# Relational graph convolution, normalisation, then two attention graph convolution layers

A Trainium2 kernel in raw Bass, and a series of changes to it. Each change is traced through the code, then its result is given.

`build` runs `prepare`, `message`, `first_norms` and two calls of `conv`, each with its own `nc.Block()` and its own semaphores, over 25 tiles of 125 nodes. `message` gathers edge records and relation rows by indirect DMA from the Pool queue, sums the rows with one-hot matmuls, and writes a table of log edge counts to `m["bias"]`. `first_norms` applies a dense layer and two normalisations to give `x`, and each `conv` computes two-head attention with that table as bias, a maximum per chunk and an `Exp`. Per-tile buffers come in pairs indexed by `par`, and counting semaphores order the engines; `pipeline_loop` drives a `step` function that handles tiles t, t - 1 and t - 2 together. Dependent Vector instructions go through `Steps`, which attaches an increment to an instruction and then waits for it on the same queue.

## The inputs

The reference program's inputs, by name, type and shape:

~~~text
x: float32 [3125, 128]
src: int32 [103125]
dst: int32 [103125]
edge_type_8: int32 [103125]
edge_weight: float32 [103125]
L0_gnn_V: float32 [4, 128, 128]
L0_gnn_w_comp: float32 [8, 4]
L0_gnn_loop_w: float32 [128, 128]
L0_gnn_bias: float32 [128]
L0_gnn_ffn_w: float32 [128, 128]
L0_gnn_ffn_b: float32 [128]
L0_gnn_ln_g: float32 [128]
L0_gnn_ln_b: float32 [128]
L1_gnn_Wq1: float32 [128, 128]
L1_gnn_bq1: float32 [128]
L1_gnn_Wk1: float32 [128, 128]
L1_gnn_bk1: float32 [128]
L1_gnn_Wv1: float32 [128, 128]
L1_gnn_bv1: float32 [128]
L1_gnn_Ws1: float32 [128, 128]
L1_gnn_bs1: float32 [128]
L1_gnn_Wq2: float32 [128, 128]
L1_gnn_bq2: float32 [128]
L1_gnn_Wk2: float32 [128, 128]
L1_gnn_bk2: float32 [128]
L1_gnn_Wv2: float32 [128, 128]
L1_gnn_bv2: float32 [128]
L1_gnn_Ws2: float32 [128, 128]
L1_gnn_bs2: float32 [128]
~~~

## The kernel

This version passes the check below. Parts that the changes do not touch are left out, as marked.

~~~python
from contextlib import ExitStack
import concourse.bass as bass
from concourse import mybir
F32 = mybir.dt.float32
BF16 = mybir.dt.bfloat16
I32 = mybir.dt.int32
U32 = mybir.dt.uint32
ALU = mybir.AluOpType
ACT = mybir.ActivationFunctionType
AX = mybir.AxisListType
NODES, EDGES, D = 3125, 103125, 128
RELS, BASES = 8, 4
HEADS, HD = 2, 64
T = 25
R = NODES // T
EC = EDGES // R
SLOTS = 64
COLS = 35
PAD = COLS * 128
PAIRS = 63
CW = 500
CH = 7
FIRST = 5
NEG = -1.0e30
FLOOR = -1.0e29
MAGIC = 12582912.0
def widths():
    return [min(CW, NODES - CW * j) for j in range(CH)]
class Steps:
    def __init__(self, eng, sem, done=0):
        self.eng, self.sem, self.done = eng, sem, done
    def __call__(self, ins):
        ins.then_inc(self.sem, 1)
        self.done = self.done + 1
        self.eng.wait_ge(self.sem, self.done)
def is_int(t):
    return isinstance(t, int)
def inside(t):
    return not is_int(t) or 0 <= t < T
def half(t, par):
    if is_int(t):
        return t // 2
    return (t - par) // 2
def wait(eng, sem, value):
    if not is_int(value) or value > 0:
        eng.wait_ge(sem, value)
def build(nc, a, out, stop_after=None):
    ctx = ExitStack()
    with ctx:
        ctx.enter_context(nc.allow_non_contiguous_dma(reason="small transposed rows"))
        def dram(name, shape, dt):
            return nc.dram_tensor(name, shape, dt, kind="Internal").ap()
        m = {
            "rel_table": dram("rel_table", (RELS * NODES, D), F32),
            "records": dram("records", (EDGES + PAD, 3), F32),
            "sources": dram("sources", (EDGES + PAD, 2), F32),
            "bias": dram("bias", (T, 128, NODES), F32),
        }
        kept = ExitStack()
        with kept:
            def sb(name, shape, dt):
                return kept.enter_context(nc.sbuf_tensor(name, shape, dt))
            m["x"] = sb("x_rows", [R, T, D], F32)
            m["xT"] = sb("xT", [128, NODES], F32)
            m["h"] = sb("h_rows", [R, T, D], F32)
            m["hT"] = sb("hT", [128, NODES], F32)
            m["eye"] = sb("eye", [128, 128], F32)
            m["ones"] = sb("ones", [128, 128], F32)
            m["starts"] = sb("starts", [128, T + 2], F32)
            m["flag"] = sb("flag", [1, 1], I32)
            m["iota"] = sb("iota", [128, 128], F32)
            m["ps"] = [kept.enter_context(nc.psum_tensor(f"ps{i}", [128, 512], F32)) for i in range(8)]
            prepare(nc, a, m)
            message(nc, a, m)
            first_norms(nc, a, m)
            if stop_after == "x1":
                dump(nc, m["x"], out)
                return
            conv(nc, a, m, 1, None)
            if stop_after == "h":
                dump(nc, m["h"], out)
                return
            conv(nc, a, m, 2, out)
def dump(nc, rows, out):
    with nc.semaphore("dumped") as s, nc.Block() as block:
        @block.sync
        def _(sp):
            sp.dma_start(out.rearrange("(t p) f -> p t f", p=R), rows[:, :, :]).then_inc(s, 16)
            sp.wait_ge(s, 16)
def prepare(nc, a, m):
    ctx = ExitStack()
    with ctx:
        def sb(name, shape, dt):
            return ctx.enter_context(nc.sbuf_tensor(name, shape, dt))
        def sem(name):
            return ctx.enter_context(nc.semaphore(name))
        x, xT, eye, ones, ps = m["x"], m["xT"], m["eye"], m["ones"], m["ps"]
        V = sb("V", [128, BASES, D], F32)
        comp = sb("comp", [128, RELS * BASES], F32)
        W = sb("W", [128, RELS, D], F32)
# ... lines 101 to 128 left out
        def _(sp):
            sp.dma_start(x[:, :, :], a["x"].rearrange("(t p) f -> p t f", p=R)).then_inc(x_in, 16)
            sp.dma_start(di[:, :], a["dst"].rearrange("(p n) -> p n", n=EC)).then_inc(e_in, 16)
            sp.dma_start(dn[0:R - 1, :], a["dst"].rearrange("(p n) -> p n", n=EC)[1:R, 0:SLOTS]).then_inc(e_in, 16)
            sp.dma_start(V[:, :, :], a["L0_gnn_V"].rearrange("b i o -> i b o")).then_inc(w_in, 16)
            sp.dma_start(comp[:, :], a["L0_gnn_w_comp"].rearrange("r b -> (r b)").partition_broadcast(128)).then_inc(w_in, 16)
            sp.dma_start(si[:, :], a["src"].rearrange("(p n) -> p n", n=EC)).then_inc(n_in, 16)
            sp.dma_start(ti[:, :], a["edge_type_8"].rearrange("(p n) -> p n", n=EC)).then_inc(n_in, 16)
# ... lines 137 to 145 left out
            for t in range(T):
                sp.wait_ge(rel_a, t + 1)
                sp.wait_ge(rel_v, t + 1)
                sp.dma_start(table[:, t], rows[:, t % 2]).then_inc(rel_out[t % 2], 16)
            sp.wait_ge(sent, 64)
            sp.wait_ge(rel_out[0], 16 * ((T + 1) // 2))
            sp.wait_ge(rel_out[1], 16 * (T // 2))
        @block.gpsimd
        def _(pool):
            nc.gpsimd.iota(m["iota"][:, :], pattern=[[1, 128]], base=0, channel_multiplier=0,
                           allow_small_or_imprecise_dtypes=True).then_inc(const, 1)
            nc.gpsimd.memset(ones[:, :], 1.0).then_inc(const, 1)
            pool.wait_ge(const, 2)
            nc.gpsimd.affine_select(out=eye[:, :], in_=ones[:, :], compare_op=ALU.is_equal, fill=0.0, base=0,
                                    pattern=[[-1, 128]], channel_multiplier=1).then_inc(const, 1)
        @block.tensor
        def _(pe):
            pe.wait_ge(x_in, 16)
            pe.wait_ge(const, 3)
            for n, (g, k) in enumerate(groups):
                if n >= 2:
# ... lines 167 to 183 left out
        def _(act):
            for n, (g, k) in enumerate(groups):
                act.wait_ge(xt_ps, n + 1)
                nc.scalar.copy(xT[:, g * R:(g + k) * R], ps[n % 2][:, 0:k * R]).then_inc(xt_ok, 1)
            for t in range(T):
                act.wait_ge(rel_ps, t + 1)
                if t >= 2:
                    act.wait_ge(rel_out[t % 2], 16 * (t // 2))
                nc.scalar.copy(rows[:, t % 2, 0:4, :], ps[4 + 2 * (t % 2)][0:R, :].rearrange("p (r f) -> p r f", f=D)).then_inc(rel_a, 1)
        @block.vector
        def _(v):
            then = Steps(v, dve)
            V_ = nc.vector
# ... lines 197 to 208 left out
            then(V_.tensor_tensor(junk[:, :], df[:, 0:EC], df[:, SLOTS:EC + SLOTS], ALU.is_equal))
            V_.tensor_reduce(count[:, T + 3:T + 4], junk[:, :], AX.X, ALU.add).then_inc(cnt_ok, 1)
            v.wait_ge(w_in, 32)
            for r in range(RELS):
                V_.tensor_scalar(W[:, r, :], V[:, 0, :], comp[:, BASES * r:BASES * r + 1], None, ALU.mult)
# ... lines 214 to 230 left out
            V_.tensor_copy(srcs[:, :, 1], cf[:, :])
            V_.scalar_tensor_tensor(srcs[:, :, 0], cf[:, :], -float(R), sf[:, :], ALU.mult, ALU.add).then_inc(src_ok, 1)
            v.wait_ge(cnt_ps, 1)
            V_.tensor_copy(m["starts"][:, :], ps[2][:, 0:T + 2])
# ... lines 235 to 241 left out
            for t in range(T):
                v.wait_ge(rel_ps, t + 1)
                if t >= 2:
                    v.wait_ge(rel_out[t % 2], 16 * (t // 2))
                V_.tensor_copy(rows[:, t % 2, 4:8, :], ps[5 + 2 * (t % 2)][0:R, :].rearrange("p (r f) -> p r f", f=D)).then_inc(rel_v, 1)
def message(nc, a, m):
    ctx = ExitStack()
    with ctx:
        def sb(name, shape, dt):
            return ctx.enter_context(nc.sbuf_tensor(name, shape, dt))
        def sem(name):
            return ctx.enter_context(nc.semaphore(name))
        h, xT, eye, ones, iota, starts, ps = (m[k] for k in ("h", "xT", "eye", "ones", "iota", "starts", "ps"))
        G = sb("gathered", [128, 2, COLS, D + 1], F32)
        A = sb("dst_onehot", [128, 2, COLS, R], F32)
# ... lines 257 to 268 left out
        loopw = sb("loop_w", [128, D + 1], F32)
        lbias = sb("loop_bias", [1, D + 1], F32)
        off = sb("unused", [64, 2, SLOTS], F32)
        codes = sb("codes", [128, 2, 2, SLOTS], F32)
        codesT = sb("codesT", [128, 2, 64], BF16)
        iob = sb("iota_b", [128, 128], BF16)
        L = sb("low_onehot", [128, PAIRS, R], BF16)
        H = sb("high_onehot", [128, PAIRS, 2 * T], BF16)
        CT = sb("countsT", [R, T, 2 * PAIRS], F32)
        bias = [sb(f"bias{i}", [128, NODES], F32) for i in range(2)]
        lns = [sb(f"ln{i}", [R, CW], F32) for i in range(2)]
        tiny = sb("tiny", [128, 1], F32)
        spare = sb("spare", [128, 1], F32)
        psA, psS, psC, psT, psK = ps[0:2], ps[2], ps[3:5], ps[5:7], ps[7]
        const, w_in, dve, gps = sem("m_const"), sem("m_w_in"), sem("dve_m"), sem("pool_m")
        at_ok, rel_ok, hot_ok, scaled = sem("at_ok"), sem("rel_ok"), sem("hot_ok"), sem("scaled")
        win_in = [sem("win_in0"), sem("win_in1")]
        g_in = [sem("g_in0"), sem("g_in1")]
        ell_in = [sem("ell_in0"), sem("ell_in1")]
        out_ok = [sem("bias_out0"), sem("bias_out1")]
        xt_ok, agg, deg_ok, st_ok, eidx_ok = sem("xt_ok_m"), sem("agg"), sem("deg_ok"), sem("st_ok"), sem("eidx_ok")
        codes_ok, codes_ps, lh_ok = sem("codes_ok"), sem("codes_ps"), sem("lh_ok")
        c_ps, c_ok, t_ps, ln_ok, masked, bias_ok = (sem("c_ps"), sem("c_ok"), sem("t_ps"), sem("ln_ok"), sem("masked"),
                                                    sem("bias_ok"))
        pairs = [min(10, PAIRS - 10 * j) for j in range(CH)]
        cw = widths()
        block = ctx.enter_context(nc.Block())
        @block.gpsimd
        def _(pool):
            nc.gpsimd.iota(lane[:, :], pattern=[[0, 1]], base=0, channel_multiplier=COLS,
                           allow_small_or_imprecise_dtypes=True).then_inc(gps, 1)
            nc.gpsimd.memset(tri[:, :, :], 1.0).then_inc(gps, 1)
            pool.wait_ge(gps, 2)
            for q in range(2):
                nc.gpsimd.affine_select(out=tri[:, q, :], in_=tri[:, q, :], compare_op=ALU.is_gt, fill=0.0,
                                        base=PAIRS * q, pattern=[[1, 64]], channel_multiplier=-1)
                nc.gpsimd.affine_select(out=tri[:, 2 + q, :], in_=tri[:, 2 + q, :], compare_op=ALU.is_equal, fill=0.0,
                                        base=PAIRS * q, pattern=[[1, 64]], channel_multiplier=-1).then_inc(gps, 1)
            pool.wait_ge(gps, 4)
            nc.gpsimd.memset(tri[:, 2, PAIRS:64], 0.0).then_inc(const, 1)
            settled = Steps(pool, gps, 4)
            def settle():
                pool.wait_ge(gps, settled.done)
                nc.gpsimd.tensor_tensor(spare[:, :], lane[:, :], lane[:, :], ALU.add).then_inc(gps, 1)
                settled.done = settled.done + 1
            def window(t, par):
                pool.wait_ge(at_ok, t + 1)
                if not is_int(t) or t >= 2:
                    pool.wait_ge(hot_ok, t - 1)
                    pool.wait_ge(scaled, t - 1)
                settle()
                nc.gpsimd.indirect_dma_start(out=win[par][:, :], out_offset=None, in_=m["records"],
                                             in_offset=bass.IndirectOffsetOnAxis(ap=widx[par][:, :], axis=0)).then_inc(win_in[par], 16)
            def step(t, par):
                settled.done = 4 + (1 + 2 * min(t, T) + max(0, t - 1) if is_int(t) else t * 3)
                if inside(t):
                    pool.wait_ge(rel_ok, t + 1)
                    if not is_int(t) or t >= 2:
                        pool.wait_ge(agg, t - 1)
                    settle()
                    for j in range(COLS):
                        nc.gpsimd.indirect_dma_start(out=G[:, par, j, 0:D], out_offset=None, in_=m["rel_table"],
                                                     in_offset=bass.IndirectOffsetOnAxis(ap=rel[par][:, j:j + 1], axis=0)).then_inc(g_in[par], 16)
                        if j == COLS // 2 and (not is_int(t) or t + 1 < T):
                            window(t + 1, 1 - par)
                u = t - 1
                if inside(u):
                    pool.wait_ge(eidx_ok, u + 1)
                    if not is_int(u) or u >= 2:
                        pool.wait_ge(codes_ok, u - 1)
                    settle()
                    for q in range(2):
                        nc.gpsimd.indirect_dma_start(out=ell[1 - par][:, q, :], out_offset=None, in_=m["sources"],
                                                     in_offset=bass.IndirectOffsetOnAxis(ap=eidx[1 - par][:, q:q + 1], axis=0)).then_inc(ell_in[1 - par], 16)
            pool.wait_ge(const, 2)
            window(0, 0)
            pipeline_loop(pool, step)
            pool.wait_ge(win_in[T % 2], 16 * ((T + 1) // 2))
        @block.sync
        def _(sp):
            sp.dma_start(loopw[:, 0:D], a["L0_gnn_loop_w"]).then_inc(w_in, 16)
            sp.dma_start(lbias[:, 0:D], a["L0_gnn_bias"].rearrange("(a n) -> a n", a=1)).then_inc(w_in, 16)
            sp.wait_ge(const, 2)
            def step(t, par):
                v = t - 2
                if inside(v):
                    sp.wait_ge(bias_ok, (v + 1) * CH)
                    sp.dma_start(m["bias"][bass.ds(v, 1), :, :].rearrange("a p n -> (a p) n"), bias[par][:, :]).then_inc(out_ok[par], 16)
            pipeline_loop(sp, step)
            sp.wait_ge(out_ok[0], 16 * ((T + 1) // 2))
            sp.wait_ge(out_ok[1], 16 * (T // 2))
        @block.vector
        def _(v_):
            V = nc.vector
# ... lines 363 to 369 left out
            V.tensor_copy(iob[:, :], iota[:, :])
            V.engine_nop().then_inc(const, 1)
            V.tensor_copy(nodes[:, :], iota[:, 0:R]).then_inc(dve, 1)
            v_.wait_ge(dve, 1)
            v_.wait_ge(const, 2)
            def window_at(t, par):
                V.tensor_tensor(widx[par][:, :], starts[:, bass.ds(t, 1)], lane[:, :], ALU.add).then_inc(at_ok, 1)
            def main(t, par, then):
                v_.wait_ge(win_in[par], (half(t, par) + 1) * 16)
# ... lines 379 to 390 left out
            def onehots(v, par, then):
# ... lines 392 to 398 left out
                V.tensor_tensor(codes[0:64, 1, 0, :], slot[:, 0, :, 1], off[:, 0, :], ALU.add)
                V.scalar_tensor_tensor(codes[0:64, 1, 1, :], slot[:, 1, :, 1], float(T), off[:, 1, :], ALU.add, ALU.add).then_inc(codes_ok, 1)
                v_.wait_ge(codes_ps, v + 1)
                wait(v_, lh_ok, v)
# ... lines 403 to 409 left out
            def sums(u, par, then):
# ... lines 411 to 419 left out
                V.tensor_copy(dab[par][:, :], psS[0:64, 2:4])
                V.tensor_scalar(eidx[par][:, :], psS[0:64, 0:2], start[:, :], None, ALU.add).then_inc(eidx_ok, 1)
            def bias_rows(v, par, then):
                if not is_int(v) or v >= 2:
                    v_.wait_ge(out_ok[par], half(v, par) * 16)
                for j in range(CH):
# ... lines 426 to 429 left out
                    v_.wait_ge(masked, n + 1)
                    V.tensor_tensor(row, row, lns[(par + j) % 2][:, 0:cw[j]], ALU.add).then_inc(bias_ok, 1)
            def step(t, par):
                base = 1 + min(t, T) + 2 * max(0, t - 2) if is_int(t) else 3 * t - 3
                then = Steps(v_, dve, base)
                if inside(t):
                    main(t, par, then)
                if inside(t - 2):
                    onehots(t - 2, par, then)
                if inside(t - 1):
                    sums(t - 1, 1 - par, then)
                if inside(t - 2):
                    bias_rows(t - 2, par, then)
# ... lines 443 to 446 left out
        def _(pe):
            pe.wait_ge(w_in, 32)
            pe.wait_ge(const, 2)
            def step(t, par):
                v, u = t - 2, t - 1
                if inside(v):
                    pe.wait_ge(codes_ok, v + 1)
                    for k in range(2):
                        last = nc.tensor.transpose(psK[:, 128 * k:128 * (k + 1)], codes[:, k].rearrange("p q s -> p (q s)"),
                                                   eye[:, :])
                    last.then_inc(codes_ps, 1)
                    pe.wait_ge(lh_ok, v + 1)
                    for j in range(CH):
                        if not is_int(v) or v * CH + j >= 2:
                            pe.wait_ge(c_ok, v * CH + j - 1)
                        for i in range(pairs[j]):
                            p = 10 * j + i
                            last = nc.tensor.matmul(psC[(par + j) % 2][0:R, 2 * T * i:2 * T * (i + 1)], L[:, p, :], H[:, p, :],
                                                    start=True, stop=True)
                        last.then_inc(c_ps, 1)
                if inside(u):
                    pe.wait_ge(deg_ok, u + 1)
                    for q in range(4):
                        last = nc.tensor.matmul(psS[0:64, q:q + 1], tri[0:R, q, :], deg[1 - par][:, :], start=True, stop=True)
                    last.then_inc(st_ok, 1)
                if inside(v):
                    pe.wait_ge(c_ok, v * CH + CH)
                    for j in range(CH):
                        if not is_int(v) or v * CH + j >= 2:
                            pe.wait_ge(ln_ok, v * CH + j - 1)
                            pe.wait_ge(masked, v * CH + j - 1)
                        for i in range(cw[j] // R):
                            last = nc.tensor.transpose(psT[(par + j) % 2][0:R, R * i:R * (i + 1)], CT[:, 4 * j + i, 0:R], eye[0:R, 0:R])
                        last.then_inc(t_ps, 1)
                if inside(t):
                    pe.wait_ge(xt_ok, t + 1)
                    if not is_int(t) or t >= 2:
                        pe.wait_ge(deg_ok, t - 1)
                    acc = psA[par][0:R, 0:D + 1]
                    nc.tensor.matmul(acc, xt[par][:, :], loopw[:, :], start=True, stop=False)
                    nc.tensor.matmul(acc, ones[0:1, 0:R], lbias[:, :], start=False, stop=False)
                    pe.wait_ge(hot_ok, t + 1)
                    pe.wait_ge(scaled, t + 1)
                    for j in range(COLS):
                        last = nc.tensor.matmul(acc, A[:, par, j, :], G[:, par, j, :], start=False, stop=(j == COLS - 1))
                    last.then_inc(agg, 1)
            pipeline_loop(pe, step)
        @block.scalar
        def _(act):
            def step(t, par):
                v = t - 2
                if inside(v):
                    if not is_int(v) or v >= 1:
                        act.wait_ge(t_ps, v * CH)
                    for j in range(CH):
                        act.wait_ge(c_ps, v * CH + j + 1)
                        k = pairs[j]
                        for q in range(2):
                            src = psC[(par + j) % 2][0:R, 0:2 * T * k].rearrange("p (i q c) -> p i q c", i=k, q=2)[:, :, q, :]
                            dst = CT[:, :, PAIRS * q + 10 * j:PAIRS * q + 10 * j + k].rearrange("p c i -> p i c")
                            last = nc.scalar.copy(dst, src)
                        last.then_inc(c_ok, 1)
                    for j in range(CH):
                        n = v * CH + j
                        act.wait_ge(t_ps, n + 1)
                        if not is_int(v) or n >= 2:
                            act.wait_ge(bias_ok, n - 1)
                        nc.scalar.activation(lns[(par + j) % 2][:, 0:cw[j]], psT[(par + j) % 2][0:R, 0:cw[j]], ACT.Ln,
                                             bias=tiny[0:R, :]).then_inc(ln_ok, 1)
                if inside(t):
                    if not is_int(t) or t >= 2:
                        act.wait_ge(agg, t - 1)
                    nc.scalar.copy(xt[par][:, :], xT[:, bass.ds(t * R, R)]).then_inc(xt_ok, 1)
                    act.wait_ge(g_in[par], (half(t, par) + 1) * (16 * COLS))
                    for j in range(COLS):
                        last = nc.scalar.mul(G[:, par, j, 0:D], G[:, par, j, 0:D], win[par][:, 3 * j + 2:3 * j + 3])
                    last.then_inc(scaled, 1)
            act.wait_ge(const, 2)
            pipeline_loop(act, step)
def pipeline_loop(eng, step):
# ... lines 527 to 533 left out
def first_norms(nc, a, m):
    ctx = ExitStack()
    with ctx:
        def sb(name, shape, dt):
            return ctx.enter_context(nc.sbuf_tensor(name, shape, dt))
        def sem(name):
            return ctx.enter_context(nc.semaphore(name))
# ... lines 541 to 558 left out
        def _(sp):
            sp.dma_start(ffn[:, :], a["L0_gnn_ffn_w"]).then_inc(w_in, 16)
            sp.dma_start(ffnb[:, :], a["L0_gnn_ffn_b"].rearrange("(a n) -> a n", a=1)).then_inc(w_in, 16)
            sp.dma_start(gain[:, :], a["L0_gnn_ln_g"].partition_broadcast(R)).then_inc(w_in, 16)
            sp.dma_start(shift[:, :], a["L0_gnn_ln_b"].partition_broadcast(R)).then_inc(w_in, 16)
        @block.gpsimd
        def _(pool):
            nc.gpsimd.memset(half_power[:, :, :], -0.5).then_inc(rooted, 1)
            for n in range(2 * len(groups)):
                k = groups[n // 2][1]
                pool.wait_ge(asked, n + 1)
                pool.wait_ge(rooted, 1)
                nc.gpsimd.tensor_tensor(rstd[:, 0:k, :], rstd[:, 0:k, :], half_power[:, 0:k, :], ALU.pow).then_inc(rooted, 1)
        @block.tensor
        def _(pe):
# ... lines 574 to 580 left out
            def turn_x(n):
                g, k = groups[n]
                pe.wait_ge(x_ok, n + 1)
                if n >= 2:
                    pe.wait_ge(t_ok, n - 1)
# ... lines 586 to 588 left out
            turn_h(0)
            pe.wait_ge(w_in, 64)
            nc.tensor.transpose(ps[6][:, 0:D], ffn[:, :], eye[:, :]).then_inc(f_ps, 1)
            pe.wait_ge(f_ok, 1)
# ... lines 593 to 607 left out
        def _(act):
            def turn(n):
                g, k = groups[n]
                act.wait_ge(t_ps, n + 1)
                nc.scalar.copy(xT[:, g * R:(g + k) * R], ps[4 + n % 2][:, 0:k * R]).then_inc(t_ok, 1)
            act.wait_ge(f_ps, 1)
            nc.scalar.copy(ffnT[:, :], ps[6][:, 0:D]).then_inc(f_ok, 1)
            for n, (g, k) in enumerate(groups):
                act.wait_ge(h_ps, n + 1)
                if n >= 2:
                    act.wait_ge(y_ps, n - 1)
                nc.scalar.copy(hT[n % 2][:, 0:k * R], ps[n % 2][:, 0:k * R]).then_inc(h_ok, 1)
                if n >= 2:
                    turn(n - 2)
            for n in range(len(groups) - 2, len(groups)):
                turn(n)
        @block.vector
        def _(v):
            then = Steps(v, dve)
            V = nc.vector
            v.wait_ge(w_in, 64)
            for n, (g, k) in enumerate(groups):
                b = y[n % 2][:, 0:k, :]
                xs = x[:, g:g + k, :]
                v.wait_ge(y_ps, n + 1)
                V.tensor_tensor(b, ps[2 + n % 2][0:R, 0:k * D].rearrange("p (t f) -> p t f", f=D), xs, ALU.add).then_inc(y_ok, 1)
                v.wait_ge(y_ok, n + 1)
                then(norm_rows(V, then, b, b, stats, mean, rstd, k, 1.0e-8, asked, lambda: v.wait_ge(rooted, 2 * n + 2)))
                then(V.tensor_tensor(b, b, gain[:, :].unsqueeze(1).to_broadcast([R, k, D]), ALU.mult))
                then(V.tensor_tensor(b, b, shift[:, :].unsqueeze(1).to_broadcast([R, k, D]), ALU.add))
                then(V.tensor_tensor(b, b, xs, ALU.add))
                norm_rows(V, then, xs, b, stats, mean, rstd, k, 1.0e-5, asked,
                          lambda: v.wait_ge(rooted, 2 * n + 3)).then_inc(x_ok, 1)
                v.wait_ge(x_ok, n + 1)
def norm_rows(V, then, to, rows, stats, mean, rstd, k, eps, asked, root):
    for i in range(k):
        last = V.bn_stats(stats[:, i, :], rows[:, i, :])
    then(last)
    for i in range(k):
        last = V.bn_aggr(mean[:, i, :], stats[:, i, :])
    then(last)
    V.tensor_scalar_add(rstd[:, 0:k, :], mean[:, 0:k, 1:2], eps).then_inc(asked, 1)
    root()
    for i in range(k):
        last = V.tensor_scalar(to[:, i, :], rows[:, i, :], mean[:, i, 0:1], rstd[:, i, :], ALU.subtract, ALU.mult)
    return last
def conv(nc, a, m, layer, out):
    ctx = ExitStack()
    with ctx:
        def sb(name, shape, dt):
            return ctx.enter_context(nc.sbuf_tensor(f"{name}_l{layer}", shape, dt))
        def sem(name):
            return ctx.enter_context(nc.semaphore(f"{name}_l{layer}"))
        x, eye, ones, ps = m["x"], m["eye"], m["ones"], m["ps"]
        inT = m["xT"] if layer == 1 else m["hT"]
        W = {c: sb("W" + c, [D, D], F32) for c in "qkvs"}
        bq, bk = sb("bq", [D, 1], F32), sb("bk", [D, 1], F32)
        bv, bs = sb("bv", [1, D], F32), sb("bs", [1, D], F32)
# ... lines 666 to 669 left out
        x_now = [sb(f"in_tile{i}", [128, R], F32) for i in range(2)]
        bias = [sb(f"bias_rows{i}", [128, NODES], F32) for i in range(2)]
        S = [sb(f"scores{i}", [R, HEADS, NODES], F32) for i in range(2)]
        PT = [sb(f"weightsT{i}", [R, CW], F32) for i in range(4)]
        mx = [sb(f"chunk_max{i}", [R, HEADS, CH], F32) for i in range(2)]
        top = sb("top", [R, HEADS], F32)
        neg = [sb(f"neg_max{i}", [R, HEADS], F32) for i in range(2)]
        den = sb("sum", [R, HEADS, 1], F32)
        rows = [sb(f"rows{i}", [R, 1, D], F32) for i in range(2)]
        skip = sb("skip", [R, D], F32)
        stats, mean, rstd = sb("stats", [R, 1, 6], F32), sb("mean", [R, 1, 2], F32), sb("rstd", [R, 1, 1], F32)
        half_power = sb("minus_half", [R, 1, 1], F32)
        spare = sb("spare", [R, 1], F32)
        names = ("w_in", "dve", "q_ps", "q_ok", "k_ok", "v_ps", "v_ok", "cur", "qk", "masked", "neg_ok", "exp_ok", "t_ps", "pa_ok",
                 "pv_ok", "pt", "sum_ps", "skip_ok", "rows_ok", "r_ps", "r_ok", "one", "fin_ok", "dve2", "asked",
                 "rooted", "carried")
        z = {n: sem(n) for n in names}
        b_in = [sem("b_in0"), sem("b_in1")]
        out_ok = [sem("rows_out0"), sem("rows_out1")]
        groups = [(g, min(4, T - g)) for g in range(0, T, 4)]
        cw = widths()
        psS, psT, psO = ps[0:4], ps[4:6], ps[6:8]
        ON_V = (1, 4, 7, 10, 13)
        NT = HEADS * CH
        on_v = [sum(c < i for c in ON_V) for i in range(NT + 1)]
        block = ctx.enter_context(nc.Block())
        def chunk_out(eng, u, i):
            if i in ON_V:
                wait(eng, z["pt"], u * len(ON_V) + (on_v[i] + 1))
            else:
                wait(eng, z["pa_ok"], u * (NT - len(ON_V)) + (i - on_v[i] + 1))
        @block.sync
        def _(sp):
            for c in "qkvs":
                sp.dma_start(W[c][:, :], a[f"L1_gnn_W{c}{layer}"]).then_inc(z["w_in"], 16)
            for b, c in ((bq, "q"), (bk, "k")):
                sp.dma_start(b[:, :], a[f"L1_gnn_b{c}{layer}"].rearrange("(n a) -> n a", a=1)).then_inc(z["w_in"], 16)
            for b, c in ((bv, "v"), (bs, "s")):
                sp.dma_start(b[:, :], a[f"L1_gnn_b{c}{layer}"].rearrange("(a n) -> a n", a=1)).then_inc(z["w_in"], 16)
            def step(t, par):
                if inside(t):
                    if not is_int(t) or t >= 2:
                        sp.wait_ge(z["masked"], (t - 1) * NT)
                    sp.dma_start(bias[par][:, :], m["bias"][bass.ds(t, 1), :, :].rearrange("a p n -> (a p) n")).then_inc(b_in[par], 16)
                if layer == 2 and inside(t - 2):
                    sp.wait_ge(z["rows_ok"], t - 1)
                    sp.dma_start(out[bass.ds((t - 2) * R, R), :], rows[par][:, 0, :]).then_inc(out_ok[par], 16)
            pipeline_loop(sp, step)
            if layer == 2:
                sp.wait_ge(out_ok[0], 16 * ((T + 1) // 2))
                sp.wait_ge(out_ok[1], 16 * (T // 2))
        @block.gpsimd
        def _(pool):
            nc.gpsimd.memset(half_power[:, :, :], -0.5)
            nc.gpsimd.memset(vals[:, :, :, HD:HD + 1], 1.0).then_inc(z["one"], 1)
            pool.wait_ge(z["one"], 1)
            pool.wait_ge(z["q_ok"], CH)
            def step(t, par):
                if inside(t):
                    if not is_int(t) or t >= 2:
                        pool.wait_ge(z["qk"], (t - 1) * NT)
                        pool.wait_ge(z["sum_ps"], t - 1)
                    nc.gpsimd.tensor_copy(q_now[par][:, :], qT[:, bass.ds(t * R, R)])
                    nc.gpsimd.tensor_copy(x_now[par][:, :], inT[:, bass.ds(t * R, R)]).then_inc(z["cur"], 1)
                if layer == 2 and inside(t - 2):
                    pool.wait_ge(z["asked"], t - 1)
                    nc.gpsimd.tensor_tensor(rstd[:, :, :], rstd[:, :, :], half_power[:, :, :], ALU.pow).then_inc(z["rooted"], 1)
            pipeline_loop(pool, step)
        @block.tensor
        def _(pe):
            pe.wait_ge(z["w_in"], 128)
            for j in range(CH):
                if j >= 2:
# ... lines 743 to 757 left out
            pe.wait_ge(z["v_ok"], len(groups))
            pe.wait_ge(z["one"], 1)
            def product(u, up, i):
                hd, c = i // CH, i % CH
# ... lines 762 to 767 left out
            def step(t, par):
                u, up, w = t - 1, 1 - par, t - 2
                for j in range(CH):
                    if inside(t):
                        if j == 0:
                            pe.wait_ge(z["cur"], t + 1)
                        if not is_int(t) or t * CH + j >= 2:
                            pe.wait_ge(z["masked"], (t * CH + (j - 1)) * 2)
                        for hd in range(HEADS):
                            lo, hi = HD * hd, HD * (hd + 1)
                            nc.tensor.matmul(psS[2 * ((par + j) % 2) + hd][0:R, 0:cw[j]], q_now[par][lo:hi, :],
                                             kT[lo:hi, CW * j:CW * j + cw[j]], start=True, stop=True).then_inc(z["qk"], 1)
                    if inside(u):
                        for i in (2 * j, 2 * j + 1):
                            hd, c = i // CH, i % CH
                            if c == 0:
                                pe.wait_ge(z["exp_ok"], u * 2 + (hd + 1))
                            if i >= 2:
                                chunk_out(pe, u, i - 2)
                            elif not is_int(u) or u >= 1:
                                chunk_out(pe, u - 1, i - 2 + NT)
                            for b in range(cw[c] // R):
                                n = 4 * c + b
                                last = nc.tensor.transpose(psT[i % 2][0:R, b * R:(b + 1) * R], S[up][:, hd, n * R:(n + 1) * R],
                                                           eye[0:R, 0:R])
                            last.then_inc(z["t_ps"], 1)
                            if i == 1 and (not is_int(u) or u >= 2):
                                pe.wait_ge(z["fin_ok"], u - 1)
                            if i >= 1:
                                product(u, up, i - 1)
                    if layer == 1 and j == 4 and inside(w):
                        pe.wait_ge(z["rows_ok"], w + 1)
                        nc.tensor.transpose(psO[par][:, 384:384 + R], rows[par][:, 0, :], eye[0:R, 0:R]).then_inc(z["r_ps"], 1)
                if inside(u):
                    product(u, up, NT - 1)
                    to = psO[up][0:R, 256:256 + D]
                    nc.tensor.matmul(to, ones[0:1, 0:R], bs[:, :], start=True, stop=False)
                    nc.tensor.matmul(to, x_now[up][:, :], W["s"][:, :], start=False, stop=True).then_inc(z["sum_ps"], 1)
            pipeline_loop(pe, step)
        @block.scalar
        def _(act):
            act.wait_ge(z["w_in"], 128)
            for j in range(CH):
                act.wait_ge(z["q_ps"], j + 1)
                nc.scalar.activation(kT[:, CW * j:CW * j + cw[j]], ps[2 + j % 2][:, 0:cw[j]], ACT.Identity, bias=bk[:, :]).then_inc(z["k_ok"], 1)
            def step(t, par):
                u, up, w = t - 1, 1 - par, t - 2
                if inside(u):
                    act.wait_ge(z["neg_ok"], u + 1)
                    for hd in range(HEADS):
                        nc.scalar.activation(S[up][:, hd, :], S[up][:, hd, :], ACT.Exp, bias=neg[up][:, hd:hd + 1]).then_inc(z["exp_ok"], 1)
                    for i in range(NT):
                        if i in ON_V:
                            continue
                        c = i % CH
                        act.wait_ge(z["t_ps"], u * NT + (i + 1))
                        if i >= 4 or not is_int(u) or u >= 1:
                            act.wait_ge(z["pv_ok"], u * NT + (i - 3))
                        nc.scalar.copy(PT[(2 * up + i) % 4][:, 0:cw[c]], psT[i % 2][0:R, 0:cw[c]]).then_inc(z["pa_ok"], 1)
                        if layer == 1 and i == 11 and inside(w):
                            turned(w, par)
                elif layer == 1 and inside(w):
                    turned(w, par)
# ... lines 831 to 835 left out
        def _(v):
            V = nc.vector
            v.wait_ge(z["w_in"], 128)
            for j in range(CH):
                v.wait_ge(z["q_ps"], j + 1)
                V.tensor_scalar(qT[:, CW * j:CW * j + cw[j]], ps[j % 2][:, 0:cw[j]], bq[:, :], float(HD) ** -0.5, ALU.add, ALU.mult).then_inc(z["q_ok"], 1)
            for n, (g, k) in enumerate(groups):
                v.wait_ge(z["v_ps"], n + 1)
                V.tensor_copy(vals[:, g:g + k, :, 0:HD], ps[4 + n % 2][0:R, 0:k * D].rearrange("p (t h f) -> p t h f", h=HEADS, f=HD)).then_inc(z["v_ok"], 1)
            def finish(w, par, then):
                v.wait_ge(z["sum_ps"], w + 1)
                O = psO[par][0:R, 0:HEADS * (HD + 1)].rearrange("p (h f) -> p h f", h=HEADS)
                then(V.tensor_scalar_max(den[:, :, :], O[:, :, HD:HD + 1], 1.0e-30))
                V.tensor_copy(skip[:, :], psO[par][0:R, 256:256 + D])
                then(V.reciprocal(den[:, :, :], den[:, :, :]))
                if layer == 2 and (not is_int(w) or w >= 2):
                    v.wait_ge(out_ok[par], half(w, par) * 16)
                for hd in range(HEADS):
                    last = V.scalar_tensor_tensor(rows[par][:, 0, HD * hd:HD * (hd + 1)], O[:, hd, 0:HD], den[:, hd, :],
                                                  skip[:, HD * hd:HD * (hd + 1)], ALU.mult, ALU.add)
                last.then_inc(z["fin_ok"], 1)
                v.wait_ge(z["fin_ok"], w + 1)
                r = rows[par]
                if layer == 1:
                    V.tensor_scalar_max(r[:, :, :], r[:, :, :], 0.0).then_inc(z["rows_ok"], 1)
                else:
                    then(V.tensor_tensor(r[:, :, :], r[:, :, :], x[:, bass.ds(w, 1), :], ALU.add))
                    norm_rows(V, then, r, r, stats, mean, rstd, 1, 1.0e-5, z["asked"],
                              lambda: v.wait_ge(z["rooted"], w + 1)).then_inc(z["rows_ok"], 1)
                v.wait_ge(z["rows_ok"], w + 1)
            CHAIN = 2 if layer == 1 else 5
            def step(t, par):
                u, up, w = t - 1, 1 - par, t - 2
                then = Steps(v, z["dve"], w * CHAIN if not is_int(w) else CHAIN * max(0, w))
                if inside(t):
                    v.wait_ge(b_in[par], (half(t, par) + 1) * 16)
                    if not is_int(t) or t >= 2:
                        v.wait_ge(z["t_ps"], (t - 1) * NT)
                        v.wait_ge(z["neg_ok"], t - 1)
                for j in range(CH):
                    if inside(t):
                        v.wait_ge(z["carried"], t * CH + j) if not is_int(t) or t * CH + j > 0 else None
                        v.wait_ge(z["qk"], (t * CH + (j + 1)) * 2)
                        V.memset(spare[:, :], 0.0).then_inc(z["carried"], 1)
                        for hd in range(HEADS):
                            lo, hi = CW * j, CW * j + cw[j]
                            V.tensor_tensor_reduce(S[par][:, hd, lo:hi], psS[2 * ((par + j) % 2) + hd][0:R, 0:cw[j]],
                                                   bias[par][0:R, lo:hi], 1.0, FLOOR, ALU.add, ALU.max,
                                                   mx[par][:, hd, j:j + 1]).then_inc(z["masked"], 1)
                    if inside(u):
                        for i in (2 * j, 2 * j + 1):
                            if i in ON_V:
                                c = i % CH
                                v.wait_ge(z["t_ps"], u * NT + (i + 1))
                                if i >= 4 or not is_int(u) or u >= 1:
                                    v.wait_ge(z["pv_ok"], u * NT + (i - 3))
                                V.tensor_copy(PT[(2 * up + i) % 4][:, 0:cw[c]], psT[i % 2][0:R, 0:cw[c]]).then_inc(z["pt"], 1)
                    if j == 1 and inside(w):
                        finish(w, par, then)
                if inside(t):
                    v.wait_ge(z["masked"], (t + 1) * NT)
                    wait(v, z["neg_ok"], t)
                    V.tensor_reduce(top[:, :], mx[par][:, :, :], AX.X, ALU.max).then_inc(z["dve2"], 1)
                    v.wait_ge(z["dve2"], t + 1)
                    if not is_int(t) or t >= 2:
                        v.wait_ge(z["exp_ok"], (t - 1) * 2)
                    V.tensor_scalar_mul(neg[par][:, :], top[:, :], -1.0).then_inc(z["neg_ok"], 1)
            pipeline_loop(v, step)
INPUTS = ['x', 'src', 'dst', 'edge_type_8', 'edge_weight', 'L0_gnn_V', 'L0_gnn_w_comp', 'L0_gnn_loop_w', 'L0_gnn_bias',
          'L0_gnn_ffn_w', 'L0_gnn_ffn_b', 'L0_gnn_ln_g', 'L0_gnn_ln_b'] + [
              f'L1_gnn_{w}{k}{l}' for l in (1, 2) for k in 'qkvs' for w in 'Wb']
def kernel(**inputs):
    import numpy as np
    import concourse.bacc as bacc
    from concourse.bass_utils import run_bass_kernel_spmd
    nc = bacc.Bacc("TRN2", target_bir_lowering=False, num_devices=1)
    arrays, args = {}, {}
    for name in INPUTS:
        value = np.ascontiguousarray(inputs[name])
        arrays[f"in_{name}"] = value
        args[name] = nc.dram_tensor(f"in_{name}", value.shape, mybir.dt.from_np(value.dtype), kind="ExternalInput").ap()
    out = nc.dram_tensor("out", (NODES, D), F32, kind="ExternalOutput").ap()
    build(nc, args, out, "none")
    return run_bass_kernel_spmd(nc, [arrays], core_ids=[0]).results[0]["out"]
~~~

## The check

Each version is built for the chip and then run in the instruction-level simulator with its race detector on. The run must end, and the outputs must be finite and agree with the reference within bounds. A version can fail by a data race (a PSUM bank conflict among them), a semaphore race, a deadlock, NaN or inf, wrong values, a read of memory that it has not written, or a refusal by the build. The simulator fills memory that was never written with NaN and refuses most reads of bytes that still belong to an earlier tile.

## Change 1, to the kernel above

~~~diff
--- before.py
+++ after.py
@@ -632,13 +632,12 @@
                 v.wait_ge(y_ps, n + 1)
                 V.tensor_tensor(b, ps[2 + n % 2][0:R, 0:k * D].rearrange("p (t f) -> p t f", f=D), xs, ALU.add).then_inc(y_ok, 1)
                 v.wait_ge(y_ok, n + 1)
-                then(norm_rows(V, then, b, b, stats, mean, rstd, k, 1.0e-8, asked, lambda: v.wait_ge(rooted, 2 * n + 2)))
+                norm_rows(V, then, b, b, stats, mean, rstd, k, 1.0e-8, asked, lambda: v.wait_ge(rooted, 2 * n + 2))
                 then(V.tensor_tensor(b, b, gain[:, :].unsqueeze(1).to_broadcast([R, k, D]), ALU.mult))
                 then(V.tensor_tensor(b, b, shift[:, :].unsqueeze(1).to_broadcast([R, k, D]), ALU.add))
                 then(V.tensor_tensor(b, b, xs, ALU.add))
-                norm_rows(V, then, xs, b, stats, mean, rstd, k, 1.0e-5, asked,
-                          lambda: v.wait_ge(rooted, 2 * n + 3)).then_inc(x_ok, 1)
-                v.wait_ge(x_ok, n + 1)
+                norm_rows(V, then, xs, b, stats, mean, rstd, k, 1.0e-5, asked, lambda: v.wait_ge(rooted, 2 * n + 3))
+                V.engine_nop().then_inc(x_ok, 1)
 def norm_rows(V, then, to, rows, stats, mean, rstd, k, eps, asked, root):
     for i in range(k):
         last = V.bn_stats(stats[:, i, :], rows[:, i, :])
@@ -650,7 +649,7 @@
     root()
     for i in range(k):
         last = V.tensor_scalar(to[:, i, :], rows[:, i, :], mean[:, i, 0:1], rstd[:, i, :], ALU.subtract, ALU.mult)
-    return last
+    then(last)
 def conv(nc, a, m, layer, out):
     ctx = ExitStack()
     with ctx:
@@ -853,17 +852,16 @@
                 for hd in range(HEADS):
                     last = V.scalar_tensor_tensor(rows[par][:, 0, HD * hd:HD * (hd + 1)], O[:, hd, 0:HD], den[:, hd, :],
                                                   skip[:, HD * hd:HD * (hd + 1)], ALU.mult, ALU.add)
-                last.then_inc(z["fin_ok"], 1)
-                v.wait_ge(z["fin_ok"], w + 1)
+                then(last)
+                V.engine_nop().then_inc(z["fin_ok"], 1)
                 r = rows[par]
                 if layer == 1:
-                    V.tensor_scalar_max(r[:, :, :], r[:, :, :], 0.0).then_inc(z["rows_ok"], 1)
+                    then(V.tensor_scalar_max(r[:, :, :], r[:, :, :], 0.0))
                 else:
                     then(V.tensor_tensor(r[:, :, :], r[:, :, :], x[:, bass.ds(w, 1), :], ALU.add))
-                    norm_rows(V, then, r, r, stats, mean, rstd, 1, 1.0e-5, z["asked"],
-                              lambda: v.wait_ge(z["rooted"], w + 1)).then_inc(z["rows_ok"], 1)
-                v.wait_ge(z["rows_ok"], w + 1)
-            CHAIN = 2 if layer == 1 else 5
+                    norm_rows(V, then, r, r, stats, mean, rstd, 1, 1.0e-5, z["asked"], lambda: v.wait_ge(z["rooted"], w + 1))
+                V.engine_nop().then_inc(z["rows_ok"], 1)
+            CHAIN = 4 if layer == 1 else 7
             def step(t, par):
                 u, up, w = t - 1, 1 - par, t - 2
                 then = Steps(v, z["dve"], w * CHAIN if not is_int(w) else CHAIN * max(0, w))
~~~

The change makes `norm_rows` wait on its last write through `then`, moves the increments of `x_ok`, `fin_ok` and `rows_ok` onto `engine_nop` instructions, and raises `CHAIN` to 4 and 7. Two things are to be checked: whether each `engine_nop` increments only after the writes it announces have landed, and whether `CHAIN` equals the `dve` increments of one `finish` in each layer.

`Steps.__call__` attaches one increment to the instruction it is given, raises `done`, and issues `wait_ge(self.sem, self.done)` on the Vector queue. `norm_rows` now ends in `then(last)`, with `last` the final one of its k `tensor_scalar` writes, and the Trainium skill's TensorE page calls the DVE strict FIFO. That wait stands between the writes to `xs` and `V.engine_nop().then_inc(x_ok, 1)`, and also before the multiply by `gain`. In `finish`, `then(last)` precedes the `fin_ok` nop, and `then(V.tensor_scalar_max(r[:, :, :], r[:, :, :], 0.0))` or `norm_rows` precedes the `rows_ok` nop. Each nop is issued after the writes it announces have landed.

Layer 1's `finish` passes four instructions to `then`: the maximum into `den`, the reciprocal, `last`, and the ReLU. Layer 2 passes the first three, the add of `x`, and three in `norm_rows`, which is seven. `CHAIN` is 4 and 7, so `w * CHAIN` is exactly what tiles 0 to w - 1 have added. The three announcing semaphores still rise by one per trip, as their waits expect.

Verdict: it passes the check.

Result: the version passed the check.

## Change 2, to the kernel above

~~~diff
--- before.py
+++ after.py
@@ -639,10 +639,13 @@
                 norm_rows(V, then, xs, b, stats, mean, rstd, k, 1.0e-5, asked,
                           lambda: v.wait_ge(rooted, 2 * n + 3)).then_inc(x_ok, 1)
                 v.wait_ge(x_ok, n + 1)
-def norm_rows(V, then, to, rows, stats, mean, rstd, k, eps, asked, root):
+def norm_rows(V, then, to, rows, stats, mean, rstd, k, eps, asked, root, spare=None):
     for i in range(k):
         last = V.bn_stats(stats[:, i, :], rows[:, i, :])
     then(last)
+    if spare is not None:
+        V.memset(spare, 0.0).then_inc(then.sem, 1)
+        then.done = then.done + 1
     for i in range(k):
         last = V.bn_aggr(mean[:, i, :], stats[:, i, :])
     then(last)
@@ -679,7 +682,7 @@
         skip = sb("skip", [R, D], F32)
         stats, mean, rstd = sb("stats", [R, 1, 6], F32), sb("mean", [R, 1, 2], F32), sb("rstd", [R, 1, 1], F32)
         half_power = sb("minus_half", [R, 1, 1], F32)
-        spare = sb("spare", [R, 1], F32)
+        spare, spare2 = sb("spare", [R, 1], F32), sb("spare2", [R, 1], F32)
         names = ("w_in", "dve", "q_ps", "q_ok", "k_ok", "v_ps", "v_ok", "cur", "qk", "masked", "neg_ok", "exp_ok", "t_ps", "pa_ok",
                  "pv_ok", "pt", "sum_ps", "skip_ok", "rows_ok", "r_ps", "r_ok", "one", "fin_ok", "dve2", "asked",
                  "rooted", "carried")
@@ -720,9 +723,7 @@
                 sp.wait_ge(out_ok[1], 16 * (T // 2))
         @block.gpsimd
         def _(pool):
-            nc.gpsimd.memset(half_power[:, :, :], -0.5)
             nc.gpsimd.memset(vals[:, :, :, HD:HD + 1], 1.0).then_inc(z["one"], 1)
-            pool.wait_ge(z["one"], 1)
             pool.wait_ge(z["q_ok"], CH)
             def step(t, par):
                 if inside(t):
@@ -861,9 +862,9 @@
                 else:
                     then(V.tensor_tensor(r[:, :, :], r[:, :, :], x[:, bass.ds(w, 1), :], ALU.add))
                     norm_rows(V, then, r, r, stats, mean, rstd, 1, 1.0e-5, z["asked"],
-                              lambda: v.wait_ge(z["rooted"], w + 1)).then_inc(z["rows_ok"], 1)
+                              lambda: v.wait_ge(z["rooted"], w + 1), spare2[:, :]).then_inc(z["rows_ok"], 1)
                 v.wait_ge(z["rows_ok"], w + 1)
-            CHAIN = 2 if layer == 1 else 5
+            CHAIN = 2 if layer == 1 else 6
             def step(t, par):
                 u, up, w = t - 1, 1 - par, t - 2
                 then = Steps(v, z["dve"], w * CHAIN if not is_int(w) else CHAIN * max(0, w))
@@ -915,5 +916,5 @@
         arrays[f"in_{name}"] = value
         args[name] = nc.dram_tensor(f"in_{name}", value.shape, mybir.dt.from_np(value.dtype), kind="ExternalInput").ap()
     out = nc.dram_tensor("out", (NODES, D), F32, kind="ExternalOutput").ap()
-    build(nc, args, out, "none")
+    build(nc, args, out)
     return run_bass_kernel_spmd(nc, [arrays], core_ids=[0]).results[0]["out"]
~~~

The change adds a counted memset of `spare2` to layer 2's `norm_rows`, raises `CHAIN` to 6, drops the `half_power` memset and the Pool wait on `one` in `conv`, and omits `stop_after`. Two things are to be checked: whether `half_power` in `conv` is written before the `ALU.pow` instruction reads it, and whether `CHAIN` equals the `dve` increments of one layer 2 `finish`.

`half_power = sb("minus_half", [R, 1, 1], F32)` is allocated anew by each `conv`. The removed `nc.gpsimd.memset(half_power[:, :, :], -0.5)` filled it; the Pool block, printed whole, now issues one memset, on `vals`. Layer 1 never reaches the power, which stands under `if layer == 2 and inside(t - 2)`. In layer 2 at t = 2, Pool waits for `asked` at 1, which the Vector engine raises on writing `rstd`, and then runs `tensor_tensor` with `ALU.pow` on `rstd` and `half_power`. The first operand is ready. The second lies in SBUF that `conv` has not written, in space that earlier phases gave back when their `ExitStack` closed. The simulator refuses that read; a chip would take leftover bits as the exponent and spoil `rstd`.

`CHAIN` is in order: the maximum into `den`, the reciprocal, the add of `x`, `bn_stats`, the memset of `spare2` and `bn_aggr` make 6 increments of `dve`. The dropped Pool wait on `one` guards nothing else, since the tensor engine keeps its own `pe.wait_ge(z["one"], 1)`. The unwritten exponent stops the run at layer 2's first tile.

Verdict: it reads memory that it has not written, or goes out of bounds.

Result: the version read memory that it had not written, or went out of bounds.

~~~text
RuntimeError: Attempt to read data for sbuf tensor minus_half_l2 (id: 160) accessed memory that's potentially conflicting with
  - bias1 (line 251, 
~~~

## Change 3, to the kernel above

~~~diff
--- before.py
+++ after.py
@@ -306,11 +306,8 @@
                                         base=PAIRS * q, pattern=[[1, 64]], channel_multiplier=-1).then_inc(gps, 1)
             pool.wait_ge(gps, 4)
             nc.gpsimd.memset(tri[:, 2, PAIRS:64], 0.0).then_inc(const, 1)
-            settled = Steps(pool, gps, 4)
             def settle():
-                pool.wait_ge(gps, settled.done)
-                nc.gpsimd.tensor_tensor(spare[:, :], lane[:, :], lane[:, :], ALU.add).then_inc(gps, 1)
-                settled.done = settled.done + 1
+                pool.wait_ge(const, 2)
             def window(t, par):
                 pool.wait_ge(at_ok, t + 1)
                 if not is_int(t) or t >= 2:
@@ -320,7 +317,6 @@
                 nc.gpsimd.indirect_dma_start(out=win[par][:, :], out_offset=None, in_=m["records"],
                                              in_offset=bass.IndirectOffsetOnAxis(ap=widx[par][:, :], axis=0)).then_inc(win_in[par], 16)
             def step(t, par):
-                settled.done = 4 + (1 + 2 * min(t, T) + max(0, t - 1) if is_int(t) else t * 3)
                 if inside(t):
                     pool.wait_ge(rel_ok, t + 1)
                     if not is_int(t) or t >= 2:
@@ -639,10 +635,13 @@
                 norm_rows(V, then, xs, b, stats, mean, rstd, k, 1.0e-5, asked,
                           lambda: v.wait_ge(rooted, 2 * n + 3)).then_inc(x_ok, 1)
                 v.wait_ge(x_ok, n + 1)
-def norm_rows(V, then, to, rows, stats, mean, rstd, k, eps, asked, root):
+def norm_rows(V, then, to, rows, stats, mean, rstd, k, eps, asked, root, spare=None):
     for i in range(k):
         last = V.bn_stats(stats[:, i, :], rows[:, i, :])
     then(last)
+    if spare is not None:
+        V.memset(spare, 0.0).then_inc(then.sem, 1)
+        then.done = then.done + 1
     for i in range(k):
         last = V.bn_aggr(mean[:, i, :], stats[:, i, :])
     then(last)
@@ -679,7 +678,7 @@
         skip = sb("skip", [R, D], F32)
         stats, mean, rstd = sb("stats", [R, 1, 6], F32), sb("mean", [R, 1, 2], F32), sb("rstd", [R, 1, 1], F32)
         half_power = sb("minus_half", [R, 1, 1], F32)
-        spare = sb("spare", [R, 1], F32)
+        spare, spare2 = sb("spare", [R, 1], F32), sb("spare2", [R, 1], F32)
         names = ("w_in", "dve", "q_ps", "q_ok", "k_ok", "v_ps", "v_ok", "cur", "qk", "masked", "neg_ok", "exp_ok", "t_ps", "pa_ok",
                  "pv_ok", "pt", "sum_ps", "skip_ok", "rows_ok", "r_ps", "r_ok", "one", "fin_ok", "dve2", "asked",
                  "rooted", "carried")
@@ -861,9 +860,9 @@
                 else:
                     then(V.tensor_tensor(r[:, :, :], r[:, :, :], x[:, bass.ds(w, 1), :], ALU.add))
                     norm_rows(V, then, r, r, stats, mean, rstd, 1, 1.0e-5, z["asked"],
-                              lambda: v.wait_ge(z["rooted"], w + 1)).then_inc(z["rows_ok"], 1)
+                              lambda: v.wait_ge(z["rooted"], w + 1), spare2[:, :]).then_inc(z["rows_ok"], 1)
                 v.wait_ge(z["rows_ok"], w + 1)
-            CHAIN = 2 if layer == 1 else 5
+            CHAIN = 2 if layer == 1 else 6
             def step(t, par):
                 u, up, w = t - 1, 1 - par, t - 2
                 then = Steps(v, z["dve"], w * CHAIN if not is_int(w) else CHAIN * max(0, w))
@@ -915,5 +914,5 @@
         arrays[f"in_{name}"] = value
         args[name] = nc.dram_tensor(f"in_{name}", value.shape, mybir.dt.from_np(value.dtype), kind="ExternalInput").ap()
     out = nc.dram_tensor("out", (NODES, D), F32, kind="ExternalOutput").ap()
-    build(nc, args, out, "none")
+    build(nc, args, out)
     return run_bass_kernel_spmd(nc, [arrays], core_ids=[0]).results[0]["out"]
~~~

The change reduces `settle` to a wait on `const`, adds a counted memset of `spare2` to layer 2's `norm_rows` with `CHAIN` 6, and omits `stop_after`. Two things are to be checked: whether each indirect DMA in `message` still starts after its indices are written and its destination is free, and whether `CHAIN` equals the `dve` increments of one layer 2 `finish`.

Pool issues `pool.wait_ge(const, 2)` before `window(0, 0)`, so the new `settle` repeats a satisfied wait. What the indirect DMAs need is in the lines around it. `window` waits for `at_ok` at t + 1, raised by the `tensor_tensor` that writes `widx[par]`, and from t = 2 for `hot_ok` and `scaled` at t - 1, so tile t - 2 has left `win[par]`. The gather into `G` waits for `rel_ok` at t + 1 and `agg` at t - 1, which is raised by the last matmul reading that half of `G`. The `ell` gather waits for `eidx_ok` at u + 1, raised by the write of `eidx`, and `codes_ok` at u - 1. The deleted `tensor_tensor` wrote only `spare`, and no printed line outside Pool waits for its `gps` count, so each DMA keeps its order.

Layer 2's `finish` adds to `dve` through the maximum into `den`, the reciprocal, the add of `x`, `bn_stats`, the memset of `spare2` and `bn_aggr`. That is 6, equal to `CHAIN`. The memset raises `then.done` without waiting, and the `then` after `bn_aggr` waits for both.

Verdict: it passes the check.

Result: the version passed the check.
